# A change to a kernel

A Trainium2 kernel in raw Bass. Each change is traced through the code before it is run; then its result is given, and at the end why.

## The inputs

From the reference program:

~~~python
kernel_name = 'mk_xattn_ffn_d1_seqx_r4_d99a1c'
~~~

The reference program's inputs, by name, type and shape:

~~~text
x: float32 [2, 1024, 256]
ctx_1024: float32 [2, 154, 256]
mask_BxSxS2_bk0: bool [2, 1024, 154]
L0_xattn_Wq: float32 [256, 256]
L0_xattn_Wkv: float32 [256, 512]
L0_xattn_Wproj: float32 [256, 256]
L0_xattn_bproj: float32 [256]
L0_ffn_router_w: float32 [8, 256]
L0_ffn_w1: float32 [8, 256, 1024]
L0_ffn_b1: float32 [8, 1024]
L0_ffn_w2: float32 [8, 1024, 256]
L0_ffn_b2: float32 [8, 256]
~~~

## The kernel

This version passes the check below. Parts that the changes do not touch are left out, as marked.

~~~python
from contextlib import ExitStack
import concourse.bass as bass
from concourse import mybir
F32 = mybir.dt.float32
F32R = mybir.dt.float32r
BF16 = mybir.dt.bfloat16
I32 = mybir.dt.int32
U8 = mybir.dt.uint8
ALU = mybir.AluOpType
ACT = mybir.ActivationFunctionType
AX_X = mybir.AxisListType.X
P = 128
NEG = -1.0e30
EPS = 1e-5
# ... lines 15 to 19 left out
TT = 4
AU = 5
UN = 10
SLOTS = 2 * UN + 1
# ... lines 24 to 47 left out
MASK_AT = (21, 22)
MAX_AT = (18, 19, 19)
PLACE_AT = (63, 69, 79)
# ... lines 51 to 56 stand in the diff
    events = []
    def at(slot, rank, step, c, i):
        events.append((slot, rank, len(events), (step, c, i)))
    for c in range(4):
        t0 = SLOTS * c
        for i in range(2 * UN):
# ... lines 63 to 67 left out
        if c < 3:
# ... lines 69 to 71 left out
            for n in range(3):
                at(t0 + LAST_DIVIDE_AT[c][n], 2, "divide", c, (1, n, None))
            for t in range(TT):
                at(t0 + FOLD_AT[c][t], 3, "fold", c, t)
            at(t0 + FOLD_AT[c][-1], 3, "std", c, None)
            for i in range(3):
# ... lines 78 to 83 stand in the diff
            at(TURN_W_AT[0], 17, "turn_w", 0, 0)
            at(TURN_W_AT[1], 17, "turn_w", 0, 1)
            at(FUSE_AT, 18, "fuse", 0, 0)
            at(SIDE_AT[0], 19, "side", 1, 0)
            at(SIDE_TURN_AT[0], 20, "side_turn", 1, 0)
        if c < 2:
            at(t0 + STATS_AT[c], 11, "stats", c + 2, 0)
            at(t0 + NORM_AT[c], 12, "norm", c + 2, 0)
            at(t0 + TURN_AT[c], 14, "turn", c + 2, 0)
            at(t0 + PROJ_AT[c], 15, "proj", c + 2, 0)
# ... lines 94 to 99 stand in the diff
    return [step for slot, _, _, step in schedule() if min(slot // SLOTS, 3) == c]
def scan_steps():
    steps = []
    between = {1: [("norm", 1, 0)], 3: [("low", 0, 0)], 7: [("small", 0, 0)], 8: [("side", 0, 0)], 9: [("mask", 0, 0)], 10: [("side_turn", 0, 0)],
               11: [("turn", 1, 0)], 19: [("vals", 0, 0), ("mask", 1, 0)]}
    for n in range(TT * AU):
        steps.append(("scan", 0, n))
        steps += between.get(n, [])
# ... lines 108 to 119 stand in the diff
    def up(self, instruction):
        instruction.then_inc(self.semaphore, 1)
        self.n += 1
    def settle(self):
        self.engine.wait_ge(self.semaphore, self.n)
def small_jobs():
    jobs = []
# ... lines 127 to 153 left out
def turn_jobs(c):
    return [(("xT", c, k), "act") for k in range(2)]
def step_jobs(steps):
# ... lines 157 to 163 stand in the diff
            jobs += key_jobs(c)
        if step == "vals":
            jobs += [(("v", c), "act"), (("vr", c), "act")]
        if step == "proj":
            jobs += proj_jobs(c)
# ... lines 169 to 174 left out
        if step in ("fuse", "side"):
# ... lines 176 to 181 left out
def build(nc, x, ctx, mask, wq, wkv, wproj, bproj, router, w1, b1, w2, b2, out):
    B, N, D = x.shape
    M = ctx.shape[1]
    H = HEADS
    DH = D // H
    E, _, F = w1.shape
    KC = D // P
    HH = H // KC
    G = H // 2
    CH = 512
    NCH = B * N // CH
    PER_B = N // CH
    T = B * N // P
# ... lines 195 to 197 left out
    CAP = max(-(-3 * B * N // (2 * E)), 1)
    JT = CAP // P
    J = E * JT
    TURNS = ((0, 1), (2,))
    FC = F // P
    ROW = D + 4
    NTOK = B * N
    SCALE = float(DH) ** -0.5
    assert TT == CH // P and JT == 3 and D == 256 and NCH == 4 and 0 < MR < RP and CAP % P == 0 and E % 2 == 0 and H * DH == D
# ... lines 207 to 212 stand in the diff
    mask_t = mask.rearrange("b (t p) m -> p (b t) m", p=P)
    out_rows = out.rearrange("b n d -> (b n) d")
    out_t = out.rearrange("b (t p) d -> p (b t) d", p=P)
    rows = nc.dram_tensor("rows", [NTOK, ROW], F32, kind="Internal").ap()
    rows_t = rows.rearrange("(t p) d -> p t d", p=P)
    k_dram = nc.dram_tensor("k_dram", [B, 2, D, MP], F32, kind="Internal").ap()
    jobs = small_jobs()
    job_at = {name: n for n, (name, _) in enumerate(jobs)}
    with ExitStack() as stack:
# ... lines 222 to 226 left out
        def sem(name):
            return stack.enter_context(nc.semaphore(name))
        bank = [stack.enter_context(nc.psum_tensor(f"bank{i}", [P, 512], F32)) for i in range(8)]
        a_bank, st_bank, o_bank, small_bank = bank[0:2], bank[2:4], bank[4:6], bank[6:8]
        t_bank, y_bank, h_bank = bank[0:2], bank[2:4], bank[4:8]
        ident = sb("ident", [P, P])
        xr = sb("xr", [P, T, ROW])
# ... lines 234 to 243 left out
        w1_sb = [sb("w1_sb0", [P, KC, F])]
        w2_sb = [sb("w2_sb0", [P, FC, D])]
        attention = ExitStack()
        sa = make(attention)
# ... lines 248 to 253 left out
        onesb = sa("onesb", [P, P], BF16)
        trib = sa("trib", [P, P], BF16)
        wq_sb = sa("wq_sb", [P, KC, D])
        wkv_sb = sa("wkv_sb", [P, KC, 2 * D])
        wp_sb = sa("wp_sb", [P, KC, D + E])
# ... lines 259 to 264 left out
        sides = sa("sides", [P, T, E])
# ... lines 266 to 270 left out
        headsel = sa("headsel", [P, HH])
        pairsel = sa("pairsel", [P, 2, P])
        zero = sa("zero", [P, 1])
# ... lines 274 to 283 stand in the diff
        k_lo = sa("k_lo", [P, KC, MP], F32R)
        v_main = [sa(f"v_main{b}", [P, H, RP]) for b in range(B)]
        v_rest = [sa(f"v_rest{b}", [P, H // 4, 4, RP]) for b in range(B)]
        mask_sb = sa("mask_sb", [P, T, M], U8)
        negm = sa("negm", [P, T, P + 4 * RP], BF16)
        maskT = [sa(f"maskT{i}", [P, 2, CH], BF16) for i in range(2)]
        stats = sa("stats", [P, TT, 6])
        stats1 = sa("stats1", [P, TT, 6])
# ... lines 292 to 304 left out
        rz = sa("rz", [P, 2, CH // RP])
        attt = sa("attt", [P, CH // RP, RP])
        att = sa("att", [P, KC, CH])
# ... lines 308 to 314 stand in the diff
        best = sa("best", [P, TT])
        onehot = sa("onehot", [P, T, E], BF16)
# ... lines 317 to 326 stand in the diff
        what = spare[:, T * P:T * (P + 2 * J)].rearrange("p (t c j) -> p t c j", t=T, c=2)
        jsel = spare[:, T * (P + 2 * J):T * (P + 3 * J)].rearrange("p (t j) -> p t j", t=T)
        attention.close()
        w1_hi, w1_lo, w2_hi, w2_lo = [], [], [], []
        for s_ in range(2):
            w1_hi.append(sb(f"w1_hi{s_}", [P, KC, F], F32R))
# ... lines 333 to 349 left out
        l_qs = [sem(f"l_qs{i}") for i in range(2)]
        l_max = [sem(f"l_max{i}") for i in range(2)]
        l_kd = sem("l_kd")
        l_rows, l_out, l_b2 = sem("l_rows"), sem("l_out"), sem("l_b2")
        l_w1 = [sem(f"l_w1_{s}") for s in range(2)]
        l_w2 = [sem(f"l_w2_{s}") for s in range(2)]
        l_first = [sem(f"l_first{j}") for j in range(JT)]
        l_gather = [sem(f"l_gather{s}") for s in range(2)]
        l_store = [sem(f"l_store{j}") for j in range(JT)]
        pool_step, dve_step = sem("pool_step"), sem("dve_step")
        consts_made, mask_made, xn_made, rstd_made, xb_made, keys_zeroed, maxima_zeroed, std_made = (
            sem("consts_made"), sem("mask_made"), sem("xn_made"), sem("rstd_made"), sem("xb_made"), sem("keys_zeroed"),
            sem("maxima_zeroed"), sem("std_made"))
        small_full, small_act, small_dve = sem("small_full"), sem("small_act"), sem("small_dve")
        scan_full, scan_read = sem("scan_full"), sem("scan_read")
# ... lines 365 to 377 stand in the diff
        h_full, h_made, y_made = sem("h_full"), sem("h_made"), sem("y_made")
        y_full = [sem(f"y_full{j}") for j in range(JT)]
        def unit_of(u):
# ... lines 381 to 383 left out
        def act_count(name):
            return sum(who == "act" for _, who in jobs[:job_at[name] + 1])
        def dve_count(name):
            return sum(who == "dve" for _, who in jobs[:job_at[name] + 1])
        def small(name):
            return small_bank[job_at[name] % 2]
# ... lines 390 to 399 left out
        def _(sp):
# ... lines 401 to 416 left out
            def proj(c):
                sp.wait_ge(qhi_made, KC * (c + 1))
                if c >= 2:
                    sp.wait_ge(st_full, 2 * UN * (c - 1))
                for blk in (0, 2, 1):
                    if blk == 1:
                        sp.wait_ge(qlo_made, KC * (c + 1))
# ... lines 424 to 427 left out
            def maxima(c):
                sp.wait_ge(small_act, act_count(("max", c)))
                if c < 2:
                    sp.wait_ge(maxima_zeroed, c + 1)
                if c >= 2:
                    sp.wait_ge(st_full, 2 * UN * (c - 1))
# ... lines 434 to 442 stand in the diff
            def load_w2(e, s):
                sp.dma_start(w2_sb[s][:, :, :], w2[e].rearrange("(k p) d -> p k d", p=P)).then_inc(l_w2[s], 16)
            load_x(0)
            sp.dma_start(ctx_sb[:, :, 0, :], ctx[:, 0:P, :].rearrange("b p d -> p b d")).then_inc(l_ctx, 16)
            sp.dma_start(ctx_sb[0:MR, :, 1, :], ctx[:, P:M, :].rearrange("b p d -> p b d")).then_inc(l_ctx, 16)
            sp.dma_start(wkv_sb[:, :, :], wkv.rearrange("(k p) d -> p k d", p=P)).then_inc(l_wkv, 16)
            sp.dma_start(r_sb[:, :], router).then_inc(l_router, 16)
            load_x(1)
            sp.dma_start(wq_sb[:, :, :], wq.rearrange("(k p) d -> p k d", p=P)).then_inc(l_wq, 16)
            sp.dma_start(mask_sb[:, :, :], mask_t).then_inc(l_mask, 16)
            sp.dma_start(wp_sb[:, :, 0:D], wproj.rearrange("(k p) d -> p k d", p=P)).then_inc(l_small, 16)
            sp.dma_start(bp_sb[:, :], bproj.rearrange("(a d) -> a d", a=1).to_broadcast([P, D])).then_inc(l_small, 16)
            sp.dma_start(b1_sb[:, :], b1.rearrange("e (f p) -> (e f) p", p=P)).then_inc(l_small, 16)
# ... lines 456 to 492 left out
        def _(pool):
            steps = Count(pool, pool_step)
            p = nc.gpsimd
            def make_consts():
# ... lines 497 to 500 left out
                steps.up(p.affine_select(out=ident[:, :], in_=ident[:, :], compare_op=ALU.not_equal, fill=1.0,
                                         base=0, pattern=[[-1, P]], channel_multiplier=1))
# ... lines 503 to 506 left out
                steps.up(p.affine_select(out=headsel[:, :], in_=headsel[:, :], compare_op=ALU.is_ge, fill=0.0,
                                         base=0, pattern=[[-DH, HH]], channel_multiplier=1))
                steps.settle()
                steps.up(p.affine_select(out=headsel[:, :], in_=headsel[:, :], compare_op=ALU.is_ge, fill=0.0,
                                         base=DH - 1, pattern=[[DH, HH]], channel_multiplier=-1))
# ... lines 512 to 515 left out
                p.memset(spent[:, :], 0.0).then_inc(consts_made, 1)
# ... lines 517 to 519 left out
            def make_more_consts():
# ... lines 521 to 523 left out
                steps.up(p.affine_select(out=trib[:, :], in_=onesb[:, :], compare_op=ALU.is_ge, fill=0.0,
                                         base=-1, pattern=[[1, P]], channel_multiplier=-1))
                steps.up(p.affine_select(out=pairsel[:, :, :], in_=pairsel[:, :, :], compare_op=ALU.is_equal, fill=0.0,
                                         base=-96, pattern=[[-1, 2], [0, P]], channel_multiplier=1))
                steps.settle()
                p.memset(spent[:, :], 0.0).then_inc(consts_made, 1)
# ... lines 530 to 542 stand in the diff
                steps.up(p.memset(xr[:, :, D + 2:ROW], 0.0))
                steps.up(p.memset(b2_row[:, :], 0.0))
                pool.wait_ge(l_b2, 48)
# ... lines 546 to 562 left out
            def make_mask(c):
                sl = slice(c * TT, (c + 1) * TT)
# ... lines 565 to 567 left out
            def make_rest_mask(c):
                sl = slice(c * TT, (c + 1) * TT)
# ... lines 570 to 597 left out
            def center():
# ... lines 599 to 610 left out
                p.tensor_tensor(r_sb[:, :], r_sb[:, :], r_half[:, 0:1].to_broadcast([E, D]), ALU.add).then_inc(centered, 1)
            def selectors(b):
                pool.wait_ge(mask_made, b + 2)
                pool.wait_ge(keys_zeroed, b + 1)
                steps.up(p.tensor_copy(ks_main[b][96:P, :, :, :], pairsel[96:P, :, :].unsqueeze(1).to_broadcast([P - 96, G, 2, P])))
                steps.settle()
                to = ks_rest[b][96:P, :, 0:2 * RP].rearrange("p g (a m) -> p g a m", a=2)
                steps.up(p.tensor_copy(to, pairsel[96:P, :, 0:RP].unsqueeze(1).to_broadcast([P - 96, G, 2, RP])))
                steps.settle()
# ... lines 620 to 627 stand in the diff
                pool.wait_ge(small_dve, dve_count(("side_turn", c)))
                sl = slice(c * TT, (c + 1) * TT)
                p.tensor_tensor(sides[:, sl, :], sides[:, sl, :], cb[:, :].unsqueeze(1).to_broadcast([P, TT, E]), ALU.add).then_inc(side_made, 1)
# ... lines 631 to 647 left out
            for stage, c in STAGES:
# ... lines 649 to 664 left out
                if stage == "mix":
                    run(mix_steps(c))
# ... lines 667 to 673 stand in the diff
                    fs = slice(n * FC // 4, (n + 1) * FC // 4)
                    p.tensor_tensor(w2_lo[e % 2][:, fs, :], w2_sb[e % 2][:, fs, :], w2_hi[e % 2][:, fs, :].bitcast(F32),
                                    ALU.subtract).then_inc(w2lo_made, 1)
            def gather(e):
                if e >= 4 or e == 3:
                    pool.wait_ge(l_gather[e % 2], 16 * JT * ((e - 1) // 2 if e % 2 == 0 else e // 2))
                for j in range(JT * e, JT * (e + 1)):
# ... lines 681 to 687 stand in the diff
                if e + 2 < E:
                    gather(e + 2)
                if e + 1 < E:
                    low2(e + 1)
                for j in range(JT):
                    pool.wait_ge(y_made, JT * e + j + 1)
                    p.indirect_dma_start(out_rows, bass.IndirectOffsetOnAxis(ap=tok_store[:, JT * e + j:JT * e + j + 1], axis=0),
                                         xg[:, JT * e + j, 0:D], None, bounds_check=NTOK - 1, oob_is_err=False).then_inc(l_store[j], 16)
# ... lines 696 to 698 left out
        def _(pe):
            mm, tr = nc.tensor.matmul, nc.tensor.transpose
            def open_small(name):
                n = job_at[name]
                if n >= 2:
                    before = jobs[n - 2][0]
                    if jobs[n - 2][1] == "act":
                        pe.wait_ge(small_act, act_count(before))
                    else:
                        pe.wait_ge(small_dve, dve_count(before))
                return small(name)
# ... lines 710 to 855 left out
            def fuse():
# ... lines 857 to 861 left out
                ins.then_inc(small_full, 1)
            def side_(c):
                pe.wait_ge(small_act, act_count(("rT",)))
                pe.wait_ge(small_act, act_count(("xT", c, KC - 1)))
                ps = open_small(("side", c))
                for k in range(KC):
                    for t in range(TT):
                        ins = mm(ps[RP * t:RP * (t + 1), 0:P], rT[:, k, :], xT[:, k, t * P:(t + 1) * P], start=(k == 0), stop=(k == KC - 1),
                                 skip_group_check=True)
                ins.then_inc(small_full, 1)
            def side_turn(c):
# ... lines 873 to 885 stand in the diff
                    if step == "scores":
                        scores(c, i)
# ... lines 888 to 899 left out
                    if step == "small":
                        turn_small()
                    if step == "place":
                        place(c)
                    if step == "slot":
# ... lines 905 to 910 stand in the diff
                        turn_w(i)
                    if step == "fuse":
# ... lines 913 to 921 left out
            def turn_small():
                pe.wait_ge(l_small, 48)
                pe.wait_ge(centered, 1)
                ps = open_small(("rT",))
                for k in range(KC):
                    ins = tr(ps[:, k * E:(k + 1) * E], r_sb[:, k * P:(k + 1) * P], ident[0:E, 0:E])
                ins.then_inc(small_full, 1)
# ... lines 929 to 940 stand in the diff
                    terms.append((onesb, onehot[:, t0 + t, :].unsqueeze(1).to_broadcast([P, TT - 1 - t, E]), t + 1))
                for n, (w, which, t) in enumerate(terms):
                    ins = mm(ps[:, t * E:width], w[:, :], which, start=(n == 0), stop=(n == len(terms) - 1), skip_group_check=True)
                ins.then_inc(small_full, 1)
            def slot(c):
                if c == 0:
                    pe.wait_ge(scan_read, TT * AU * NCH)
# ... lines 948 to 1046 left out
        def _(act):
            a = nc.scalar
            def full(name):
                act.wait_ge(small_full, job_at[name] + 1)
                return small(name)
# ... lines 1052 to 1100 left out
            def maxima(c):
# ... lines 1102 to 1104 left out
                a.activation(nmT[:, :], ps[0:H, :], ACT.Copy, scale=-1.0).then_inc(small_act, 1)
            def exponentials(c, i):
                n = 2 * UN * c + i
                hf, u = divmod(n, UN)
                act.wait_ge(st_full, n + 1)
                if hf:
                    act.wait_ge(pv_done, 3 * (hf - 1) + pv_batch_of(u) + 1)
                a.activation(pt[:, n % UN, :], st_bank[n % 2][:, :], ACT.Exp, scale=SCALE).then_inc(exp_done, 1)
            def turned_w(n):
                ps = full(("turn_w", n))
                if n == 0:
                    a.activation(wpT[:, :, 0:KC, :], ps[:, :].rearrange("p (k a n) -> p k a n", k=KC, a=KC), ACT.Copy).then_inc(small_act, 1)
                else:
                    a.activation(wpT[:, :, KC, :], ps[:, :].rearrange("p (k a n) -> p k a n", k=KC, a=KC)[:, :, 0, :], ACT.Copy).then_inc(small_act, 1)
            def fused():
# ... lines 1120 to 1133 stand in the diff
                        exponentials(c, i)
                    if step == "turn":
                        turned_x(c)
# ... lines 1137 to 1148 left out
                    if step == "small":
                        ps = full(("rT",))
                        a.activation(rT[:, :, 0:E], ps[:, 0:KC * E].rearrange("p (k e) -> p k e", e=E), ACT.Copy).then_inc(small_act, 1)
                        ps = full(("b1T",))
                        a.activation(b1T[:, :], ps[:, 0:E * FC], ACT.Copy).then_inc(small_act, 1)
                    if step == "turn_w":
                        turned_w(i)
                    if step == "fuse":
# ... lines 1157 to 1162 stand in the diff
                        maxima(c)
            def zero_maxima(i):
                a.activation(qs[i][96:P, :, :], zero[96:P, 0:1].unsqueeze(2).to_broadcast([P - 96, G, CH]), ACT.Copy).then_inc(maxima_zeroed, 1)
            act.wait_ge(consts_made, 1)
            zero_maxima(0)
            for stage, c in STAGES:
# ... lines 1169 to 1178 left out
                if stage == "scan":
                    run(scan_steps())
                    zero_maxima(1)
# ... lines 1182 to 1192 stand in the diff
                    a.activation(warm[:, :], zero[:, 0:1], ACT.Gelu)
            def turned(e, s):
                for part_, js in enumerate(TURNS):
# ... lines 1196 to 1199 left out
                    a.activation(to, src, ACT.Copy).then_inc(gT_made, 1)
# ... lines 1201 to 1225 left out
            def high1(s):
# ... lines 1227 to 1238 left out
        def _(dve):
            steps = Count(dve, dve_step)
            v = nc.vector
            def full(name):
                dve.wait_ge(small_full, job_at[name] + 1)
                return small(name)
# ... lines 1245 to 1309 left out
            def divide(c, half, n, t):
                hf = 2 * c + half
                t0, t1 = (0, TT) if t is None else (t, t + 1)
# ... lines 1313 to 1328 left out
                if n == 2:
                    if half == 0 and c:
                        dve.wait_ge(small_full, job_at[("fold", c - 1, TT - 1)] + 1)
                    v.transpose(att[:, half, toks], attt[:, blks, :].rearrange("p k j -> p (k j)")).then_inc(att_made, t1 - t0)
            def fold(c, t):
                if t == 0:
                    dve.wait_ge(xb_made, c + 1)
                    dve.wait_ge(side_made, c + 1)
# ... lines 1337 to 1355 stand in the diff
                sl = slice(c * TT, (c + 1) * TT)
                v.tensor_tensor(sides[:, sl, :], ps[:, 0:P].rearrange("p (t j) -> p t j", j=RP)[:, :, 0:E],
                                std1[:, sl].unsqueeze(2).to_broadcast([P, TT, E]), ALU.mult).then_inc(small_dve, 1)
# ... lines 1359 to 1365 stand in the diff
                                    ALU.subtract).then_inc(below_made, 1)
                if i == 1:
                    dve.wait_ge(below_made, c + 1)
                    if c == 0:
                        dve.wait_ge(consts_made, 3)
                    steps.up(v.scalar_tensor_tensor(out=rank[:, :, :], in0=below[:, :, :], scalar=0.0, in1=first[:, :, :],
                                                    op0=ALU.is_ge, op1=ALU.mult))
                    steps.settle()
                    steps.up(v.tensor_reduce(best[:, :], rank[:, :, :], AX_X, ALU.max))
                    steps.settle()
                    v.tensor_tensor(onehot[:, sl, :], rank[:, :, :], best[:, :].unsqueeze(2).to_broadcast([P, TT, E]),
                                    ALU.is_equal).then_inc(onehot_made, 1)
                    if c < NCH - 1:
                        dve.wait_ge(onehot_made, c + 1)
# ... lines 1380 to 1388 stand in the diff
                    steps.settle()
                    v.reciprocal(xr[:, sl, D + 2], lsum[:, :]).then_inc(gate_made, 1)
            def run(list_):
                for step, c, i in list_:
                    if step == "stats":
# ... lines 1394 to 1401 stand in the diff
                        scan(c, i)
                    if step == "max":
                        maxima(c)
                    if step == "divide":
                        divide(c, *i)
# ... lines 1407 to 1410 left out
                    if step == "pick":
                        pick(c, i)
                    if step == "place":
                        place(c)
                    if step == "proj":
# ... lines 1416 to 1451 stand in the diff
                dve.wait_ge(slots_full, 1)
                v.tensor_scalar(tok_load[:, :], a_bank[0][:, 0:J], FAR, float(NTOK - 1), ALU.add, ALU.min).then_inc(tok_made, 1)
                steps.up(v.tensor_scalar(tok_store[:, :], a_bank[0][:, 0:J], FAR, None, ALU.add))
                for m in range(1, JT):
                    steps.up(v.tensor_scalar(past[:, m - 1, :], a_bank[1][0:1, 0:E], float(m * P + 1), None, ALU.is_ge))
# ... lines 1457 to 1462 left out
            def low1(s, n, quarter):
                if quarter == 0:
                    dve.wait_ge(w1hi_made, n)
                fs = slice(quarter * (F // 4), (quarter + 1) * (F // 4))
                v.tensor_tensor(w1_lo[s][:, :, fs], w1_sb[s][:, :, fs], w1_hi[s][:, :, fs].bitcast(F32), ALU.subtract).then_inc(w1lo_made, 1)
            def low2(s, n):
                dve.wait_ge(w2hi_made, n)
                for q in range(4):
                    fs = slice(q * FC // 4, (q + 1) * FC // 4)
# ... lines 1472 to 1488 left out
                    fill()
            def normalise_first(j):
                dve.wait_ge(l_first[j], 16)
# ... lines 1492 to 1506 stand in the diff
                dve.wait_ge(t_full, e * len(TURNS))
                for j in range(JT):
                    r = xg[:, e * JT + j, :]
                    v.tensor_scalar(gn[:, s, j, :], r[:, 0:D], r[:, D:D + 1], r[:, D + 1:D + 2],
                                    ALU.subtract, ALU.mult).then_inc(gn_made, 1)
            def turned_part(e, s, part_):
# ... lines 1513 to 1515 left out
                v.tensor_tensor(to, src, turned_aps(gT_hi, s, part_, js)[0].bitcast(F32), ALU.subtract).then_inc(gTlo_made, 1)
# ... lines 1517 to 1552 left out
def kernel(**inputs):
# ... lines 1554 to 1559 left out
    for name in _INS:
        a = _np.ascontiguousarray(inputs[name])
        arrays[f"in_{name}_dram"] = a
        args.append(nc.dram_tensor(f"in_{name}_dram", a.shape, _mybir.dt.from_np(a.dtype), kind="ExternalInput").ap())
    for i, (shape, dtype) in enumerate(_OUTS):
        dt = _mybir.dt.from_np(_np.dtype(dtype))
        args.append(nc.dram_tensor(f"out_{i}_dram", shape, dt, kind="ExternalOutput").ap())
# ... lines 1567 to 1569 left out
~~~

## The check

Each version is built for the chip and then run in the instruction-level simulator with its race detector on. The run must end, and the outputs must be finite and agree with the reference within bounds. A version can fail by a data race, a semaphore race, a deadlock, NaN or inf, wrong values, a read of memory that it has not written, or a refusal by the build. The simulator fills memory that was never written with NaN and refuses most reads of bytes that still belong to an earlier tile.

## Change 1, to the kernel above

~~~diff
--- before.py
+++ after.py
@@ -51,6 +51,9 @@
 SLOT_AT = (72, 74, 94)
 TURN_W_AT = (0, 0)
 FUSE_AT = 1
+HIGH1_AT = (4, 6, 8, 10)
+LOW1_AT = (11, 13, 15, 17)
+ADD_AT = 18
 SIDE_AT = (4, 14, 21)
 SIDE_TURN_AT = (6, 16, 22)
 def schedule():
@@ -78,6 +81,8 @@
                 at(t0 + ROUTE_AT[c] + i, 4, "pick", c, i)
             at(PLACE_AT[c], 7, "place", c, 0)
             at(SLOT_AT[c], 8, "slot", c, 0)
+        if c == 3:
+            at(t0 + ADD_AT, 23, "add", 3, 0)
         if c == 0:
             at(KEYS_AT, 9, "keys", 1, 0)
             at(SPREAD_AT, 10, "spread", 1, 0)
@@ -94,6 +99,9 @@
             at(t0 + MASK_AT[c], 16, "mask", c + 2, 0)
             at(t0 + SIDE_AT[c + 1], 19, "side", c + 2, 0)
             at(t0 + SIDE_TURN_AT[c + 1], 20, "side_turn", c + 2, 0)
+    for q in range(4):
+        at(3 * SLOTS + HIGH1_AT[q], 22, "high1", 3, q)
+        at(3 * SLOTS + LOW1_AT[q], 22, "low1", 3, q)
     assert SLOT_AT[0] < SLOT_AT[1] < SLOT_AT[2] and PLACE_AT[0] < PLACE_AT[1] < PLACE_AT[2]
     return sorted(events)
 def mix_steps(c):
@@ -108,12 +116,11 @@
     return steps + [("max", 0, 0)]
 def tail_steps(c):
     steps = []
-    for i in range(1 + TT):
-        if i < TT:
-            steps += [("divide", c, (1, n, i)) for n in range(3)]
-        if i:
-            steps += [("fold", c, i - 1), ("std", c, i - 1)]
-    return steps + [("pick", c, i) for i in range(3)] + [("place", c, 0), ("slot", c, 0)]
+    for i in range(TT):
+        steps += [("divide", c, (1, n, i)) for n in range(3)]
+    for i in range(TT):
+        steps += [("fold", c, i), ("std", c, i)]
+    return steps + [("pick", c, 0), ("pick", c, 1), ("place", c, 0), ("slot", c, 0)]
 class Count:
     def __init__(self, engine, semaphore):
         self.engine, self.semaphore, self.n = engine, semaphore, 0
@@ -157,7 +164,7 @@
     jobs = []
     for step, c, t in steps:
         if step in ("fold", "place"):
-            jobs.append(((step, c, t), "dve"))
+            jobs.append(((step, c, t), "act" if step == "fold" and c == 3 else "dve"))
         if step == "turn":
             jobs += turn_jobs(c)
         if step == "keys":
@@ -207,6 +214,8 @@
     KS_DMAS = 16 * 3 * 2 * 2
     QS_DMAS = 16 * 3 * 4
     FAR = float(2 * NTOK)
+    WHOLE = float(2 ** 23)
+    assert E * CAP < 2 ** 22
     HB = 4
     B2R = 2 * RP + E
     x_t = x.rearrange("b (t p) d -> p (b t) d", p=P)
@@ -274,10 +283,11 @@
         neghalf = sa("neghalf", [P, TT])
         var2 = sa("var2", [P, TT])
         lane = sa("lane", [P, P])
-        part = sa("part", [P, 1])
-        tilefirst = sa("tilefirst", [P, T, J])
         first = sa("first", [P, TT, E])
-        ebase = sa("ebase", [P, T, E])
+        ebase = sa("ebase", [P, E], BF16)
+        limit = sa("limit", [P, E])
+        lane128 = sa("lane128", [P, J])
+        parts = sa("parts", [P, T, 2, J], BF16)
         ctx_sb = sa("ctx_sb", [P, B, 2, D])
         ctxT = sa("ctxT", [P, KC, MP])
         k_hi = sa("k_hi", [P, KC, MP], F32R)
@@ -308,7 +318,6 @@
         lg = sa("lg", [P, TT, E])
         lmax = sa("lmax", [P, TT])
         below = sa("below", [P, TT, E])
-        scaled = sa("scaled", [P, TT, E])
         lex = sa("lex", [P, TT, E])
         lsum = sa("lsum", [P, TT])
         rank = sa("rank", [P, TT, E])
@@ -317,10 +326,13 @@
         count = sa("count", [P, E])
         before = sa("before", [P, NCH - 1, E], BF16)
         cum = sa("cum", [P, T, E])
-        ebs = sa("ebs", [P, T, E])
+        lims = sa("lims", [P, TT, E])
+        last = sa("last", [P, TT])
+        low7 = sa("low7", [P, TT], I32)
+        row = sa("row", [P, T])
         pos = sa("pos", [P, T])
         jslot = sa("jslot", [P, T])
-        over = sa("over", [P, T, JT])
+        over = sa("over", [P, TT])
         b2_left = ot[0:B2R, 0, 0:D]
         spare = negm[:, :, :].rearrange("p t m -> p (t m)")
         psel = spare[:, 0:T * P].rearrange("p (t m) -> p t m", t=T)
@@ -365,13 +377,12 @@
         st_full, exp_done, pv_done, pv_turned, att_made = sem("st_full"), sem("exp_done"), sem("pv_done"), sem("pv_turned"), sem("att_made")
         qhi_made, qlo_made, khi_made, kdhi_made, klo_made = (
             sem("qhi_made"), sem("qlo_made"), sem("khi_made"), sem("kdhi_made"), sem("klo_made"))
-        values_filled, sel_made, max_made, scaled_made = sem("values_filled"), sem("sel_made"), sem("max_made"), sem("scaled_made")
+        values_filled, sel_made, max_made, x1_made = sem("values_filled"), sem("sel_made"), sem("max_made"), sem("x1_made")
         mask_main_made = sem("mask_main_made")
-        xn_dve, var_made, rstd1_made, var2_made = sem("xn_dve"), sem("var_made"), sem("rstd1_made"), sem("var2_made")
+        xn_dve, var_made, rstd1_made, aggr_made = sem("xn_dve"), sem("var_made"), sem("rstd1_made"), sem("aggr_made")
         centered, dev_made, side_made = sem("centered"), sem("dev_made"), sem("side_made")
         below_made, lex_made, gate_made, onehot_made, before_made, what_made, slots_full, tok_made, more_made = (
             sem("below_made"), sem("lex_made"), sem("gate_made"), sem("onehot_made"), sem("before_made"), sem("what_made"), sem("slots_full"), sem("tok_made"), sem("more_made"))
-        gathers_issued = sem("gathers_issued")
         gn_made, t_full, gT_made = sem("gn_made"), sem("t_full"), sem("gT_made")
         w1hi_made, w1lo_made, w2hi_made, w2lo_made, hlo_made, gTlo_made = (
             sem("w1hi_made"), sem("w1lo_made"), sem("w2hi_made"), sem("w2lo_made"), sem("hlo_made"), sem("gTlo_made"))
@@ -434,9 +445,16 @@
                 for a in range(2):
                     sp.dma_start(qs[c % 2][96 + a:97 + a, :, :].bitcast(F32), nmT[a:H:2, :].bitcast(F32)).then_inc(l_max[c % 2], 16)
             def store_rows(c):
-                sp.wait_ge(gate_made, c + 1)
                 sl = slice(c * TT, (c + 1) * TT)
-                sp.dma_start(rows_t[:, sl, :], xr[:, sl, :]).then_inc(l_rows, 16)
+                if c < NCH - 1:
+                    sp.wait_ge(gate_made, c + 1)
+                    sp.dma_start(rows_t[:, sl, :], xr[:, sl, :]).then_inc(l_rows, 16)
+                else:
+                    for t in range(TT):
+                        sp.wait_ge(x1_made, t + 1)
+                        sp.dma_start(rows_t[:, c * TT + t, 0:D], xr[:, c * TT + t, 0:D]).then_inc(l_rows, 16)
+                    sp.wait_ge(gate_made, c + 1)
+                    sp.dma_start(rows_t[:, sl, D:ROW], xr[:, sl, D:ROW]).then_inc(l_rows, 16)
                 sp.dma_start(out_t[:, sl, :], xr[:, sl, 0:D]).then_inc(l_out, 16)
             def load_w1(e, s):
                 sp.dma_start(w1_sb[s][:, :, :], w1[e].rearrange("(k p) f -> p k f", p=P)).then_inc(l_w1[s], 16)
@@ -530,13 +548,17 @@
             def make_late_consts():
                 steps.up(p.iota(lane[:, :], pattern=[[1, P]], base=0, channel_multiplier=0,
                                 allow_small_or_imprecise_dtypes=True))
-                steps.up(p.iota(part[:, :], pattern=[[0, 1]], base=0, channel_multiplier=1,
-                                allow_small_or_imprecise_dtypes=True))
-                steps.up(p.iota(tilefirst[:, :, :], pattern=[[P, T], [0, J]], base=-int(FAR), channel_multiplier=0,
-                                allow_small_or_imprecise_dtypes=True))
                 steps.up(p.iota(first[:, :, :], pattern=[[0, TT], [-1, E]], base=E, channel_multiplier=0,
                                 allow_small_or_imprecise_dtypes=True))
-                steps.up(p.iota(ebase[:, :, :], pattern=[[0, T], [JT, E]], base=0, channel_multiplier=0,
+                steps.up(p.iota(ebase[:, :], pattern=[[JT, E]], base=0, channel_multiplier=0,
+                                allow_small_or_imprecise_dtypes=True))
+                steps.up(p.iota(limit[:, :], pattern=[[CAP, E]], base=CAP + int(WHOLE), channel_multiplier=0,
+                                allow_small_or_imprecise_dtypes=True))
+                steps.up(p.iota(lane128[:, :], pattern=[[P, J]], base=int(WHOLE), channel_multiplier=0,
+                                allow_small_or_imprecise_dtypes=True))
+                steps.up(p.iota(parts[:, :, 0, :], pattern=[[0, T], [0, J]], base=0, channel_multiplier=1,
+                                allow_small_or_imprecise_dtypes=True))
+                steps.up(p.iota(parts[:, :, 1, :], pattern=[[P, T], [0, J]], base=-int(FAR), channel_multiplier=0,
                                 allow_small_or_imprecise_dtypes=True))
                 for e in range(E):
                     steps.up(p.memset(bits[:, :, e:e + 1], float(4 ** e)))
@@ -620,8 +642,10 @@
                 pool.engine_nop().then_inc(sel_made, 1)
             def std_x1(c, t):
                 first_, last_ = (0, TT) if t is None else (t, t + 1)
-                pool.wait_ge(var2_made, c * TT + last_)
+                pool.wait_ge(aggr_made, c * TT + last_)
                 sl = slice(c * TT + first_, c * TT + last_)
+                steps.up(p.tensor_scalar(var2[:, first_:last_], xr[:, sl, D + 1], EPS, None, ALU.add))
+                steps.settle()
                 p.tensor_tensor(xr[:, sl, D + 1], var2[:, first_:last_], neghalf[:, first_:last_], ALU.pow).then_inc(rstd_made, last_ - first_)
             def side_bias(c):
                 pool.wait_ge(small_act, act_count(("fuse", 0)))
@@ -667,7 +691,7 @@
                 if stage == "tail":
                     run(tail_steps(c))
             pool.wait_ge(tok_made, 1)
-            pool.wait_ge(l_rows, 16 * NCH)
+            pool.wait_ge(l_rows, 16 * (NCH + TT))
             def low2(e):
                 pool.wait_ge(w2hi_made, e + 1)
                 for n in range(4):
@@ -681,7 +705,6 @@
                     p.indirect_dma_start(xg[:, j, :], None, rows, bass.IndirectOffsetOnAxis(ap=tok_load[:, j:j + 1], axis=0),
                                          bounds_check=NTOK - 1, oob_is_err=False).then_inc(l_gather[e % 2] if e else l_first[j], 16)
             gather(0)
-            pool.engine_nop().then_inc(gathers_issued, 1)
             gather(1)
             pool.wait_ge(l_out, 16 * NCH)
             for e in range(E):
@@ -873,13 +896,37 @@
                 pe.wait_ge(small_act, act_count(("side", c)))
                 ps = open_small(("side_turn", c))
                 tr(ps[:, 0:P], side[:, :], ident[:, :]).then_inc(small_full, 1)
+            def last_bank(t):
+                return a_bank[1] if t == 0 else small(("fold", NCH - 1, 1)) if t == 1 else st_bank[t - 2]
+            def last_add(t):
+                tt = (NCH - 1) * TT + t
+                if t == 0:
+                    pe.wait_ge(scan_read, TT * AU * NCH)
+                    pe.wait_ge(xb_made, NCH)
+                    pe.wait_ge(side_made, NCH)
+                if t == 1:
+                    open_small(("fold", NCH - 1, 1))
+                if t > 1:
+                    pe.wait_ge(exp_done, 2 * UN * NCH)
+                ps = last_bank(t)
+                mm(ps[:, 0:D], ident[:, :], xr[:, tt, 0:D], start=True, stop=False, skip_group_check=True)
+                mm(ps[:, D:D + E], ident[:, :], sides[:, tt, :], start=False, stop=False, skip_group_check=True)
             def fold(c, t):
-                pe.wait_ge(att_made, TT * (2 * c + 1) + t + 1)
                 if c == 0 and t == 0:
                     pe.wait_ge(small_act, act_count(("fuse", 0)))
-                ps = open_small(("fold", c, t))
+                if c == NCH - 1:
+                    ps = last_bank(t)
+                    if t == 0:
+                        last_add(1)
+                        last_add(2)
+                    if t == 2:
+                        last_add(3)
+                else:
+                    ps = open_small(("fold", c, t))
+                pe.wait_ge(att_made, TT * (2 * c + 1) + t + 1)
                 for k in range(KC):
-                    ins = mm(ps[:, 0:D + E], att[:, k, t * P:(t + 1) * P], wp_sb[:, k, :], start=(k == 0), stop=(k == KC - 1))
+                    ins = mm(ps[:, 0:D + E], att[:, k, t * P:(t + 1) * P], wp_sb[:, k, :], start=(k == 0 and c < NCH - 1), stop=(k == KC - 1),
+                             skip_group_check=True)
                 ins.then_inc(small_full, 1)
             def run(steps):
                 for step, c, i in steps:
@@ -905,6 +952,8 @@
                         slot(c)
                     if step == "scan":
                         scan(c, i)
+                    if step == "add":
+                        last_add(0)
                     if step == "fold":
                         fold(c, i)
                     if step == "turn_w":
@@ -929,12 +978,14 @@
                 ps = open_small(("b1T",))
                 tr(ps[:, 0:E * FC], b1_sb[:, :], ident[0:E * FC, 0:E * FC]).then_inc(small_full, 1)
             def place(c):
+                if c == 0:
+                    pe.wait_ge(consts_made, 3)
                 pe.wait_ge(onehot_made, c + 1)
                 if c:
                     pe.wait_ge(before_made, c)
                 ps = open_small(("place", c, 0))
                 t0, width = c * TT, TT * E
-                terms = [(trib, onehot[:, t0:t0 + TT, :], 0)]
+                terms = [(trib, onehot[:, t0:t0 + TT, :], 0), (onesb, ebase[:, :].unsqueeze(1).to_broadcast([P, TT, E]), 0)]
                 if c:
                     terms.append((onesb, before[:, c - 1, :].unsqueeze(1).to_broadcast([P, TT, E]), 0))
                 for t in range(TT - 1):
@@ -1120,14 +1171,32 @@
                 ps = full(("fuse", 0))
                 a.activation(wp_sb[:, :, D:D + E], ps[:, 0:KC * E].rearrange("p (a e) -> p a e", e=E), ACT.Copy)
                 a.activation(cb[:, :], ps[:, KC * E:(KC + 1) * E], ACT.Copy).then_inc(small_act, 1)
+            def first_high1(quarter):
+                if quarter == 0:
+                    act.wait_ge(l_w1[0], 16)
+                    act.wait_ge(st_full, 2 * UN * (NCH - 1))
+                fs = slice(quarter * (F // 4), (quarter + 1) * (F // 4))
+                ins = a.activation(w1_hi[0][:, :, fs], w1_sb[0][:, :, fs], ACT.Copy)
+                if quarter == 3:
+                    ins.then_inc(w1hi_made, 1)
             def sided(c):
                 ps = full(("side", c))
                 if c:
                     act.wait_ge(small_full, job_at[("side_turn", c - 1)] + 1)
                 a.activation(side[:, :], ps[:, 0:P], ACT.Copy).then_inc(small_act, 1)
+            def folded(c, t):
+                if t == 0:
+                    act.wait_ge(onehot_made, c)
+                act.wait_ge(small_full, job_at[("fold", c, t)] + 1)
+                ps = a_bank[1] if t == 0 else small(("fold", c, 1)) if t == 1 else st_bank[t - 2]
+                a.activation(xr[:, c * TT + t, 0:D], ps[:, 0:D], ACT.Copy).then_inc(x1_made, 1)
+                a.activation(lg[:, t, :], ps[:, D:D + E], ACT.Copy).then_inc(small_act, 1)
             def likely(c):
-                act.wait_ge(scaled_made, c + 1)
-                a.activation(lex[:, :, :], scaled[:, :, :], ACT.Exp).then_inc(lex_made, 1)
+                act.wait_ge(below_made, c + 1)
+                act.wait_ge(rstd_made, (c + 1) * TT)
+                for t in range(TT):
+                    ins = a.activation(lex[:, t, :], below[:, t, :], ACT.Exp, scale=xr[:, c * TT + t, D + 1:D + 2])
+                ins.then_inc(lex_made, 1)
             def run(steps):
                 for step, c, i in steps:
                     if step == "scores":
@@ -1157,6 +1226,10 @@
                         fused()
                     if step == "side":
                         sided(c)
+                    if step == "high1":
+                        first_high1(i)
+                    if step == "fold" and c == NCH - 1:
+                        folded(c, i)
                     if step == "pick" and i == 1:
                         likely(c)
                     if step == "max":
@@ -1182,11 +1255,9 @@
                 if stage == "mix":
                     run(mix_steps(c))
                 if stage == "split":
-                    act.wait_ge(l_w1[0], 16)
                     act.wait_ge(l_w2[0], 16)
                     act.wait_ge(st_full, 2 * UN * NCH)
                     act.wait_ge(pv_done, 3 * 2 * NCH)
-                    a.activation(w1_hi[0][:, :, :], w1_sb[0][:, :, :], ACT.Copy).then_inc(w1hi_made, 1)
                     a.activation(w2_hi[0][:, :, :], w2_sb[0][:, :, :], ACT.Copy).then_inc(w2hi_made, 1)
                 if stage == "tail":
                     run(tail_steps(c))
@@ -1337,19 +1408,20 @@
                     if c:
                         dve.wait_ge(gate_made, c)
                         dve.wait_ge(onehot_made, c)
+                tt = c * TT + t
+                if c == NCH - 1:
+                    dve.wait_ge(x1_made, t + 1)
+                    steps.up(v.bn_stats(stats1[:, t, :], xr[:, tt, 0:D]))
+                    steps.settle()
+                    v.bn_aggr(xr[:, tt, D:D + 2], stats1[:, t, :]).then_inc(aggr_made, 1)
+                    return
                 ps = full(("fold", c, t))
-                tt = c * TT + t
                 v.tensor_tensor(lg[:, t, :], ps[:, D:D + E], sides[:, tt, :], ALU.add)
                 v.tensor_tensor(xr[:, tt, 0:D], ps[:, 0:D], xr[:, tt, 0:D], ALU.add).then_inc(small_dve, 1)
                 dve.wait_ge(small_dve, dve_count(("fold", c, t)))
                 steps.up(v.bn_stats(stats1[:, t, :], xr[:, tt, 0:D]))
                 steps.settle()
-                steps.up(v.bn_aggr(xr[:, tt, D:D + 2], stats1[:, t, :]))
-            def std(c, t):
-                first_, last_ = (0, TT) if t is None else (t, t + 1)
-                steps.settle()
-                sl = slice(c * TT + first_, c * TT + last_)
-                v.tensor_scalar(var2[:, first_:last_], xr[:, sl, D + 1], EPS, None, ALU.add).then_inc(var2_made, last_ - first_)
+                v.bn_aggr(xr[:, tt, D:D + 2], stats1[:, t, :]).then_inc(aggr_made, 1)
             def side_turn(c):
                 ps = full(("side_turn", c))
                 dve.wait_ge(dev_made, c + 1)
@@ -1359,7 +1431,10 @@
             def pick(c, i):
                 sl = slice(c * TT, (c + 1) * TT)
                 if i == 0:
-                    dve.wait_ge(small_dve, dve_count(("fold", c, TT - 1)))
+                    if c < NCH - 1:
+                        dve.wait_ge(small_dve, dve_count(("fold", c, TT - 1)))
+                    else:
+                        dve.wait_ge(small_act, act_count(("fold", c, TT - 1)))
                     steps.up(v.tensor_reduce(lmax[:, :], lg[:, :, :], AX_X, ALU.max))
                     steps.settle()
                     v.tensor_tensor(below[:, :, :], lg[:, :, :], lmax[:, :].unsqueeze(2).to_broadcast([P, TT, E]),
@@ -1380,9 +1455,6 @@
                         steps.up(v.tensor_reduce(count[:, :], onehot[:, 0:(c + 1) * TT, :].rearrange("p t e -> p e t"), AX_X, ALU.add))
                         steps.settle()
                         v.tensor_copy(before[:, c, :], count[:, :]).then_inc(before_made, 1)
-                    dve.wait_ge(rstd_made, (c + 1) * TT)
-                    v.tensor_tensor(scaled[:, :, :], below[:, :, :], xr[:, sl, D + 1].unsqueeze(2).to_broadcast([P, TT, E]),
-                                    ALU.mult).then_inc(scaled_made, 1)
                 if i == 2:
                     dve.wait_ge(lex_made, c + 1)
                     steps.up(v.tensor_reduce(lsum[:, :], lex[:, :, :], AX_X, ALU.add))
@@ -1394,8 +1466,6 @@
                         stats_(c)
                     if step == "norm":
                         norm(c)
-                    if step == "std":
-                        std(c, i)
                     if step == "low":
                         proj(c)
                     if step == "scan":
@@ -1416,36 +1486,37 @@
                         proj(c)
                     if step == "keys":
                         keys(c)
+                    if step == "low1":
+                        low1(0, 1, i)
                     if step == "spread":
                         for half in range(KC):
                             spread(c, half)
             def place(c):
                 sl = slice(c * TT, (c + 1) * TT)
+                dve.wait_ge(onehot_made, c + 1)
+                steps.up(v.tensor_tensor(lims[:, :, :], onehot[:, sl, :], limit[:, :].unsqueeze(1).to_broadcast([P, TT, E]), ALU.mult))
+                steps.settle()
+                steps.up(v.tensor_reduce(last[:, :], lims[:, :, :], AX_X, ALU.add))
                 ps = full(("place", c, 0))
-                dve.wait_ge(onehot_made, c + 1)
-                v.tensor_tensor(cum[:, sl, :], ps[:, 0:TT * E].rearrange("p (t e) -> p t e", e=E), onehot[:, sl, :],
-                                ALU.mult).then_inc(small_dve, 1)
-                steps.up(v.tensor_tensor(ebs[:, sl, :], ebase[:, sl, :], onehot[:, sl, :], ALU.mult))
+                v.scalar_tensor_tensor(out=cum[:, sl, :], in0=ps[:, 0:TT * E].rearrange("p (t e) -> p t e", e=E), scalar=WHOLE,
+                                       in1=onehot[:, sl, :], op0=ALU.add, op1=ALU.mult).then_inc(small_dve, 1)
                 dve.wait_ge(small_dve, dve_count(("place", c, 0)))
-                steps.settle()
                 steps.up(v.tensor_reduce(pos[:, sl], cum[:, sl, :], AX_X, ALU.add))
-                steps.up(v.tensor_reduce(jslot[:, sl], ebs[:, sl, :], AX_X, ALU.add))
-                steps.settle()
-                for m in range(1, JT + 1):
-                    steps.up(v.tensor_scalar(over[:, sl, m - 1], pos[:, sl], float(m * P), None, ALU.is_ge))
-                steps.settle()
-                for m in range(1, JT + 1):
-                    steps.up(v.tensor_tensor(jslot[:, sl], jslot[:, sl], over[:, sl, m - 1], ALU.add))
-                    steps.up(v.scalar_tensor_tensor(out=pos[:, sl], in0=over[:, sl, m - 1], scalar=-float(P) if m < JT else float(NTOK),
-                                                    in1=pos[:, sl], op0=ALU.mult, op1=ALU.add))
-                    steps.settle()
+                steps.settle()
+                steps.up(v.tensor_scalar(low7[:, :], pos[:, sl].bitcast(I32), P - 1, None, ALU.bitwise_and))
+                steps.up(v.tensor_tensor(over[:, :], pos[:, sl], last[:, :], ALU.is_ge))
+                steps.settle()
+                if c == NCH - 1:
+                    pick(c, 2)
+                steps.up(v.tensor_tensor(jslot[:, sl], pos[:, sl], low7[:, :], ALU.subtract))
+                steps.up(v.scalar_tensor_tensor(out=row[:, sl], in0=over[:, :], scalar=float(NTOK), in1=low7[:, :], op0=ALU.mult, op1=ALU.add))
+                steps.settle()
+                steps.up(v.tensor_tensor(jsel[:, sl, :], lane128[:, :].unsqueeze(1).to_broadcast([P, TT, J]),
+                                         jslot[:, sl].unsqueeze(2).to_broadcast([P, TT, J]), ALU.is_equal))
                 steps.up(v.tensor_tensor(psel[:, sl, :], lane[:, :].unsqueeze(1).to_broadcast([P, TT, P]),
-                                         pos[:, sl].unsqueeze(2).to_broadcast([P, TT, P]), ALU.is_equal))
-                steps.up(v.tensor_tensor(jsel[:, sl, :], lane[:, 0:J].unsqueeze(1).to_broadcast([P, TT, J]),
-                                         jslot[:, sl].unsqueeze(2).to_broadcast([P, TT, J]), ALU.is_equal))
-                steps.settle()
-                steps.up(v.tensor_scalar(what[:, sl, 0, :], jsel[:, sl, :], part[:, 0:1], None, ALU.mult))
-                steps.up(v.tensor_tensor(what[:, sl, 1, :], jsel[:, sl, :], tilefirst[:, sl, :], ALU.mult))
+                                         row[:, sl].unsqueeze(2).to_broadcast([P, TT, P]), ALU.is_equal))
+                steps.settle()
+                steps.up(v.tensor_tensor(what[:, sl, :, :], jsel[:, sl, :].unsqueeze(2).to_broadcast([P, TT, 2, J]), parts[:, sl, :, :], ALU.mult))
                 steps.settle()
                 dve.engine_nop().then_inc(what_made, 1)
             def fill():
@@ -1492,15 +1563,10 @@
                 v.tensor_scalar(gn[:, 0, j, :], xg[:, j, 0:D], xg[:, j, D:D + 1], xg[:, j, D + 1:D + 2],
                                 ALU.subtract, ALU.mult).then_inc(gn_made, 1)
             def first_tokens():
-                dve.wait_ge(gathers_issued, 1)
-                low1(0, 1, 0)
-                low1(0, 1, 1)
                 normalise_first(0)
                 normalise_first(1)
-                low1(0, 1, 2)
                 turned_part(0, 0, 0)
                 normalise_first(2)
-                low1(0, 1, 3)
                 turned_part(0, 0, 1)
             def normalise(e, s, uses):
                 dve.wait_ge(l_gather[s], uses * (16 * JT))
~~~

### Trace

1. The hunks in order.
- Constants and `schedule`: `HIGH1_AT`, `LOW1_AT`, `ADD_AT`; new steps "high1", "low1", "add" in chunk 3.
- `tail_steps`: divides first, then folds; `("pick", c, 2)` leaves the list.
- `step_jobs`: fold of chunk 3 becomes an "act" job.
- `WHOLE`, 2^23, and an assert.
- Tiles: `part`, `tilefirst`, `scaled`, `ebs` go; `limit`, `lane128`, `parts`, `lims`, `last`, `low7`, `row` come; `ebase` becomes BF16 [P, E]; `over` shrinks.
- Semaphores: `x1_made` and `aggr_made` replace `scaled_made` and `var2_made`; `gathers_issued` goes.
- SP `store_rows`: chunk 3 in five row DMAs; Pool waits `16 * (NCH + TT)`.
- Pool: new iotas; `std_x1` adds EPS itself.
- PE: `last_add`, new `fold`, an `ebase` term in `place`.
- ACT: `first_high1`, `folded`, a scaled `likely`; split loses w1_hi.
- DVE: `fold`, `pick`, `place`, `low1` inside mix 3, a shorter `first_tokens`.

2. Schedule. "high1" sits at slots 63+4, 6, 8, 10 = 67, 69, 71, 73; "low1" at 74, 76, 78, 80; "add" at 81. All divide by SLOTS = 21 to 3, so they run in mix 3. `low1(0, 1, 0)` waits `w1hi_made` 1, raised by quarter 3 at slot 73 on ACT. ACT waits `l_w1[0]` and `st_full` 60, which is the end of chunk 2's scores and precedes mix 3. Where SP issues that w1 load is left out; its source and its destination `w1_sb[0]` belong to no attention tile. No cycle is shown.

3. Does early w1_hi/w1_lo hit live attention bytes? Both are allocated after `attention.close()`, so they lie over attention tiles. Lines 248 to 253 and 333 to 349 are left out, so the exact overlay is not printed. Sizes: CAP = 3·2048/(2E), and JT = 3 requires CAP 384, so E = 8. `L0_ffn_w1` is [8, 256, 1024], so F = 1024, giving 8 KiB each for hi and lo. One `qs` buffer is [P, G, CH] in four-byte words, 16 KiB if G = 8. `act.wait_ge(st_full, 2 * UN * (NCH - 1))` is exactly the last read of `qs[0]`, by chunk 2; DVE inherits it through `w1hi_made`. That is consistent with both halves lying on `qs[0]`, but it is not proved. It remains the largest residue.

4. Jobs. Let fold(3,0) be job n. Fold(3,1) is n+1 and uses its small bank; `open_small` waits for job n−1, the last earlier user of that parity. Folds 0, 2 and 3 use `a_bank[1]`, `st_bank[0]`, `st_bank[1]` but still raise `small_full` in job order. Place(3) is n+4; it waits `small_act` for n+2 and, before that, `onehot_made` 4. That last count follows DVE's earlier reads of the bank of parity n. Numbers agree on both sides.

5. PSUM bits. `last_add` writes columns 0:D with `start=True`, which clears the whole bank's bits; the `sides` matmul with `start=False` lands on clear bits in D:D+E and overwrites. The Trainium skill (PSUM) says a matmul without the first flag adds where set and overwrites where clear. The fold then has `start=(k == 0 and c < NCH - 1)`, False, so both matmuls add. The sum equals the old DVE addition of `xr` and `sides`.

6. Banks free? `a_bank[1]`: `pe.wait_ge(scan_read, TT * AU * NCH)` covers every scan read. DVE later reads `a_bank[1][0:1, 0:E]` for counts. If `slot` wrote them before chunk 3, `last_add(0)` would destroy them; the body is left out. The totals need chunk 3's `onehot`, and `before` holds only three prefixes, so writing them in slot(3) is the natural reading. By then `onehot_made` 4 has ordered ACT's reads. `st_bank`: `exp_done` 80 closes the exponentials.

7. Operands of `last_add`: `xb_made` 4 and `side_made` 4 are awaited at t = 0 on PE. ACT overwrites `xr` only after `small_full` for that fold, raised by a later matmul on the same PE. `lg`: `act.wait_ge(onehot_made, c)` with c = 3 follows DVE's reads of `lg` for chunk 2, since DVE waits `below_made` before computing `onehot`. Closed.

8. Statistics. DVE waits `x1_made` t+1, then `bn_stats`, settle, `bn_aggr` raising `aggr_made`. Total 16; Pool waits c·4 + last. Pool writes `var2`, settles, then pow writes `xr[..., D+1]`. Reuse of `var2` and `stats1` in the next chunk is behind `gate_made`, because gate needs `lex_made`, which needs `rstd_made`. Closed.

9. `likely`: waits `below_made` and `rstd_made`, then four Exp with a [P, 1] scale; only the last increments. ACT's queue is strict FIFO by the Trainium skill's tensor page. That alone speaks of order rather than visibility, yet `fused` signals its first write `wp_sb` through its second instruction in just this manner, a form the printed passing kernel depends on. Values: exp(scale·below) is the old product.

10. Gate in chunk 3. `pick(3, 2)` now runs inside `place(3)`. PE's place(3) needs `onehot_made` and `before_made`, not gate, so no cycle. SP waits `x1_made` 1 to 4, then `gate_made` 4. Row DMAs: 3 + 4 + 1 = 8 = NCH + TT, so 128 is met exactly.

11. `place` arithmetic. `ebase` is 3e, at most 21, exact in BF16; all-ones weights sum 128 copies to 384e. `cum` = 2^23 + 384e + rank where onehot is 1, else 0; all integers below 2^24, exact. Example e = 2, rank 130: pos = 2^23 + 898; bits & 127 = 2; `jslot` = 2^23 + 896; `lane128` matches j = 7 = 3·2 + 1. Right. Rank 384: `last` = 2^23 + 1152 = pos, `over` = 1, `row` ≥ 2048, no lane matches. Right. `parts`: 0..127 and −4096 + 128t down to −2176 in magnitude are exact in BF16.

12. Legality. `bitwise_and` has I32 in and out; subtraction with an I32 input is converted to fp32 by the engine. `what` takes three free dims, within the three-dimensional patterns the Trainium skill gives for tensor_tensor. These producers are followed by `steps.settle()` before their readers: `lims`, `pos`/`last`, `low7`/`over`, `jslot`/`row`, `jsel`/`psel`; `cum` is followed by the `small_dve` wait.

13. First reads of constants: PE place(0) waits `consts_made` 3; DVE waits it in pick(0, 1), before place(0). Space: about 1.5 KiB of `tilefirst` goes and the same of `parts` comes; `ebs` and `scaled` fall. No shortage.

14. `low1` is defined ahead of the stage loop's `fill()` tail; its four increments of `w1lo_made` are the same number as before. Removing `gathers_issued` takes both its increment and its only printed wait.

15. Weighing: no printed line breaks. The riskiest new access is w1_hi/w1_lo written during chunk 3 over attention bytes; the line that closes it is the `st_full` wait, carried to DVE by `w1hi_made`, if the overlay is `qs[0]`. Were it otherwise, a data race would come first. The forecast is a pass.

Verdict before the run: it passes the check (chance of passing: 69 in 100).

### Result

The version passed the check.

## Why change 1 passed

A near version failed with a data race:

~~~text
PsumBankConflict: PSUM bank conflict (core 0): Activation READ(bank6) and the earlier DVE READ(bank6) both use PSUM bank 6, partitions 0-31, and nothing orders them: the earlier instruction is DVE instruction #319 and engine Activation is only synchronized with DVE instructions through #313.
Prior Instruction I-5482 : DVE BNStats wait:S[small_full]>=63 out=[dt.float32@stats1_set:[[24, 128], [1, 6]]] in=[dt.float32@bank6_set:[[512, 128], [1, 256]]]  update:S[tail_read]++1
Current Instruction I-4169 : ACT Activation wait:S[small_full]>=63 out=[dt.float32@lg_set:[[32, 128], [1, 8]]] in=[dt.float32@bank6_set+256:[[512, 128], [1, 8]], 0, 1, 0] func=ActivationFunctionType.Copy 
~~~

From that version to this one (the hunks that bear on the fault; 6 others are left out):

~~~diff
--- before.py
+++ after.py
@@ -376,5 +378,5 @@
         qhi_made, qlo_made, khi_made, kdhi_made, klo_made = (
             sem("qhi_made"), sem("qlo_made"), sem("khi_made"), sem("kdhi_made"), sem("klo_made"))
-        values_filled, sel_made, max_made, tail_read = sem("values_filled"), sem("sel_made"), sem("max_made"), sem("tail_read")
+        values_filled, sel_made, max_made, x1_made = sem("values_filled"), sem("sel_made"), sem("max_made"), sem("x1_made")
         mask_main_made = sem("mask_main_made")
         xn_dve, var_made, rstd1_made, aggr_made = sem("xn_dve"), sem("var_made"), sem("rstd1_made"), sem("aggr_made")
@@ -1170,7 +1188,8 @@
                 if t == 0:
                     act.wait_ge(onehot_made, c)
-                ps = full(("fold", c, t))
-                a.activation(lg[:, t, :], ps[:, D:D + E], ACT.Copy)
-                a.activation(xr[:, c * TT + t, 0:D], ps[:, 0:D], ACT.Copy).then_inc(small_act, 1)
+                act.wait_ge(small_full, job_at[("fold", c, t)] + 1)
+                ps = a_bank[1] if t == 0 else small(("fold", c, 1)) if t == 1 else st_bank[t - 2]
+                a.activation(xr[:, c * TT + t, 0:D], ps[:, 0:D], ACT.Copy).then_inc(x1_made, 1)
+                a.activation(lg[:, t, :], ps[:, D:D + E], ACT.Copy).then_inc(small_act, 1)
             def likely(c):
                 act.wait_ge(below_made, c + 1)
@@ -1390,11 +1409,12 @@
                         dve.wait_ge(gate_made, c)
                         dve.wait_ge(onehot_made, c)
-                ps = full(("fold", c, t))
                 tt = c * TT + t
                 if c == NCH - 1:
-                    v.bn_stats(stats1[:, t, :], ps[:, 0:D]).then_inc(tail_read, 1)
-                    dve.wait_ge(tail_read, t + 1)
+                    dve.wait_ge(x1_made, t + 1)
+                    steps.up(v.bn_stats(stats1[:, t, :], xr[:, tt, 0:D]))
+                    steps.settle()
                     v.bn_aggr(xr[:, tt, D:D + 2], stats1[:, t, :]).then_inc(aggr_made, 1)
                     return
+                ps = full(("fold", c, t))
                 v.tensor_tensor(lg[:, t, :], ps[:, D:D + E], sides[:, tt, :], ALU.add)
                 v.tensor_tensor(xr[:, tt, 0:D], ps[:, 0:D], xr[:, tt, 0:D], ALU.add).then_inc(small_dve, 1)
~~~

The easiest place to break was the last chunk's `fold`, where ACT and DVE both want one PSUM result. The near version let `v.bn_stats(stats1[:, t, :], ps[:, 0:D])` and ACT's `lg` copy read the same `ps`. The message shows both waiting on `small_full` >= 63 and reading bank 6, columns 0:256 and 256:264. Neither output carries an offset, so the tile is t = 0. Nothing orders the two engines after that shared wait.

The rule is in the message and in the Trainium skill's PSUM page: two engines on one bank and quadrant collide, read against read and at disjoint columns too.

In the passing version ACT alone evacuates the bank. `a.activation(xr[:, c * TT + t, 0:D], ps[:, 0:D], ACT.Copy).then_inc(x1_made, 1)` signals the SBUF write itself, and DVE runs `dve.wait_ge(x1_made, t + 1)` before taking statistics from `xr`. `full(("fold", c, t))` moved below the last chunk's `return`, so DVE has no PSUM operand there. ACT's later `lg` read of the bank may then overlap DVE freely. That `lg` copy raises `small_act`, which `open_small` awaits for place(3); place(3) takes the small bank that fold(3, 1) does not use, and the later use of fold(3, 1)'s bank through `h_bank` is in lines left out. The near run speaks only for this pair; the bank moves to `a_bank[1]` and `st_bank` have no failing run here.

On a chip. No chip run of this version is shown, and a pass in the simulator leaves that open.

The trace in hindsight. The forecast was right. Step 8 decided it, with "DVE waits `x1_made` t+1, then `bn_stats`", but it treated this as data order and left unsaid that DVE thereby stays off ACT's bank. Step 15 instead ranked the w1_hi/w1_lo overlay as riskiest. Recounted: slots 67 to 73, 74 to 80 and 81; `st_full` 60; `exp_done` 80; row count 128; pos offset 898 giving j = 7. All agree. Step 3 rested on left-out allocations and a guess (G = 8), step 6 on the unseen `slot` body, step 2 on the unseen w1 load. The pass settles those doubts for the simulator only.

To carry over. When a change moves PSUM evacuation to another engine, list every engine that still reads that bank after the shared matmul semaphore; two readers at disjoint columns need an order, or the second should read the SBUF copy behind the copy's own semaphore.
